# A change to a kernel

A Trainium2 kernel in raw Bass. Each change is traced through the code before it is run; then its result is given, and at the end why.

## The inputs

From the reference program:

~~~python
kernel_name = 'mk_adaln_d1_jaxref_r8_1b6c1e'
~~~

The reference program's inputs, by name, type and shape:

~~~text
L0_attn_hidden_states: float32 [2, 1024, 128]
L0_attn_W_in: float32 [512, 128]
L0_attn_W_x: float32 [40, 256]
L0_attn_W_dt: float32 [256, 8]
L0_attn_b_dt: float32 [256]
L0_attn_A_log: float32 [256, 16]
L0_attn_W_bc: float32 [32, 256]
L0_attn_W_zy: float32 [256, 256]
L0_attn_W_mix: float32 [256, 256]
L0_attn_D: float32 [256]
L0_attn_ln_gamma: float32 [256]
L0_attn_ln_beta: float32 [256]
L0_attn_W_out: float32 [128, 256]
L0_ffn_Ws1: float32 [128, 512]
L0_ffn_bs1: float32 [512]
L0_ffn_Ws2: float32 [256, 128]
L0_ffn_bs2: float32 [128]
L0_ffn_We1: float32 [12, 128, 768]
L0_ffn_be1: float32 [12, 768]
L0_ffn_We2: float32 [12, 384, 128]
L0_ffn_be2: float32 [12, 128]
L0_ffn_Wr: float32 [128, 12]
L0_ffn_br: float32 [12]
L0_c: float32 [2, 128]
L0_wmod: float32 [128, 768]
~~~

## The kernel

This version passes the check below. Parts that the changes do not touch are left out, as marked.

~~~python
import concourse.bass as bass
from concourse import mybir
from concourse.alu_op_type import AluOpType as ALU
from contextlib import ExitStack
import numpy as np
F32 = mybir.dt.float32
U32 = mybir.dt.uint32
ACT = mybir.ActivationFunctionType
AX = mybir.AxisListType
NB, L, DM = 2, 1024, 128
DI, NS, RK = 256, 16, 8
T = 256
NC = L // T
NT = T // 128
NTT = NB * NT
EV = 9
STEP = 0.99
EPS = 1e-5
NTILE = DI * NS // 128
NG = 8
UC = EV * NB
XW = DI + 2 * NS
NE, HR, HS = 12, 384, 256
TAU = 1.5
TOK = NB * T
def log1p_coefficients(degree):
    k = np.arange(degree + 1)
    at = 0.5 + 0.5 * np.cos(np.pi * (k + 0.5) / (degree + 1))
    fit = np.polynomial.chebyshev.Chebyshev.fit(at, np.log1p(at) / at, degree, domain=[0, 1])
    return [float(x) for x in fit.convert(kind=np.polynomial.polynomial.Polynomial).coef]
def adaln_block_kernel(nc, hidden, WinT, WxT, Wdt9, AlogS, WbcT, WzyT, WmixT, chanT, WoutT,
                       Ws1, bs1T, Ws2, bs2T, We1, be1T, We2, be2, Wr, br, cT, wmod, consts, out):
    ctx = ExitStack()
    with ctx:
        def sb(name, shape, dt=F32):
            return ctx.enter_context(nc.sbuf_tensor(name, shape, dt))
        def ps(name, shape):
            return ctx.enter_context(nc.psum_tensor(name, shape, F32))
        def sem(name):
            return ctx.enter_context(nc.semaphore(name))
        ident = sb("ident", [128, 128])
# ... lines 42 to 46 left out
        imix = sb("imix", [128, 2, DI])
        wbc = sb("wbc", [128, 2, 2 * NS])
# ... lines 49 to 65 left out
        X = sb("X", [128, NTT, DM])
# ... lines 67 to 70 left out
        delta = sb("delta", [128, NTT, DI])
        xm = sb("xm", [128, NTT, XW])
        decay = sb("decay", [128, NTILE, NB, T])
        yT = sb("yT", [128, NB, 2, T + 1])
# ... lines 75 to 77 left out
        xD = sb("xD", [128, NB, NT, DI])
        bcs = sb("bcs", [128, NT, 2, NS])
        sq = sb("sq", [128, NT, 2, NS])
        ss = sb("ss", [128, NT, 2])
        sdb = sb("sdb", [128, NT, 2])
        rn = sb("rn", [128, NT, 2])
        Bn = sb("Bn", [128, NT, NS])
        U = sb("U", [128, 4, NT, 8, 128])
        cexp = sb("cexp", [128, NT, NS, 32])
        crep = sb("crep", [128, NB, 4, T])
        hring = sb("hring", [128, 4, 4, T])
        gring = sb("gring", [128, 4, 4, T])
        yTs = sb("yTs", [128, 2, T])
        st = sb("st", [128, NTT, 6])
        mv = sb("mv", [128, NTT, 2])
        sd = sb("sd", [128, NTT])
# ... lines 94 to 98 left out
        yps = ps("yps", [128, 2, 512])
        mm = ps("mm", [128, 2, 512])
# ... lines 101 to 107 left out
        dt_exp = sem("dt_exp"); dt_relu = sem("dt_relu"); poly = sem("poly"); delta_ok = sem("delta_ok")
        drep_p = sem("drep_p"); drep_a = sem("drep_a"); dbank = sem("dbank"); decay_ok = sem("decay_ok")
        y_zero = sem("y_zero")
        mix_mm = sem("mix_mm"); bc_ok = sem("bc_ok"); m_step = sem("m_step"); bc_sd = sem("bc_sd")
        rn_ok = sem("rn_ok"); v_ok = sem("v_ok"); bn_ok = sem("bn_ok"); xd_ok = sem("xd_ok")
        cexp_ok = sem("cexp_ok"); crep_mm = sem("crep_mm"); crep_ok = sem("crep_ok")
        quarter = sem("quarter"); u_ok = sem("u_ok"); scanned = sem("scanned"); carried = sem("carried")
# ... lines 115 to 127 left out
        def alone(eng):
            eng.nop(nofuse=True)
# ... lines 130 to 143 left out
        NW = 14 + 2 + 2 + 2
        def geg(e):
            return hflat[:, (e % 2) * 1536:(e % 2) * 1536 + 1536].rearrange("p (k t) -> p k t", k=3)
        def actw(e):
            return gflat[:, (e % 2) * 1536:(e % 2) * 1536 + 1536].rearrange("p (k t) -> p k t", k=3)
# ... lines 149 to 161 left out
        def abank(n):
            return ups[:, n % 3, :]
        def gbank(n):
            return (ups[:, 3, :], yps[:, 0, :], yps[:, 1, :])[n % 3]
# ... lines 166 to 168 left out
            def load(dst, src, s=w_in):
                sp.dma_start(dst, src).then_inc(s, 16)
# ... lines 171 to 211 left out
        NFW = 3 + 2 * NE + 2
        @block.gpsimd
        def _(pool):
# ... lines 215 to 218 left out
            def multiply(u, b, first=False):
                for g in range(NG):
                    q = g // 2
                    if g == 0:
                        pool.wait_ge(crep_ok, u * 2 + 2)
                    pool.wait_ge(scanned, u * 16 + 2 * g + 2)
                    if not (first and g < 4):
                        pool.wait_ge(summed, u * 8 + g - 3)
                    nc.gpsimd.tensor_tensor(
                        gring[:, g % 4, :, :], hring[:, g % 4, :, :],
                        crep[:, b, q:q + 1, :].to_broadcast([128, 4, T]), ALU.mult).then_inc(g_ok, 1)
            with pool.Fori(0, NC) as c:
                pool.wait_ge(x_mid, c + 1)
                alone(pool)
                nc.gpsimd.memset(yT[:, :, :, :], 0.0).then_inc(y_zero, 1)
                pool.wait_ge(delta_ok, c + 1)
                alone(pool)
# ... lines 236 to 258 left out
        def _(act):
            A = nc.scalar.activation
            act.wait_ge(w_in, 16 * NW)
            A(silc[:, :], silc[:, :], ACT.Silu).then_inc(silu_c, 1)
            A(Aneg[:, :], Aneg[:, :], ACT.Exp).then_inc(a_exp, 1)
            def form(vu, b, first=False):
                act.wait_ge(bc_ok, vu + 1)
                A(sdb[:, :, :], ss[:, :, :], ACT.Sqrt).then_inc(bc_sd, 1)
                act.wait_ge(rn_ok, vu + 1)
                if first:
                    pass
                for tt in range(NT):
                    A(cexp[:, tt, :, :], bcs[:, tt, 1, :].rearrange("p (n o) -> p n o", o=1).to_broadcast([128, NS, 32]),
                      ACT.Copy, scale=rn[:, tt, 1:2]).then_inc(cexp_ok, 1)
                act.wait_ge(bn_ok, vu + 1)
                act.wait_ge(v_ok, vu + 1)
                for q in range(4):
                    if not first:
                        act.wait_ge(u_ok, vu * 16 + 4 * q - 12)
                    for n in range(4):
                        for tt in range(NT):
                            last = A(U[:, q, tt, :, 32 * n:32 * n + 32],
                                     v[:, b, tt, :].rearrange("p (k d) -> p k d", k=8),
                                     ACT.Copy, scale=Bn[:, tt, 4 * q + n:4 * q + n + 1])
                    last.then_inc(quarter, 1)
                    if q == 1:
                        act.wait_ge(crep_mm, vu + 1)
                        for k in range(2):
                            A(crep[:, b, 2 * k:2 * k + 2, :].rearrange("p q t -> p (q t)"), mm[:, k, :],
                              ACT.Copy).then_inc(crep_ok, 1)
            def normalise(w, b, last=False):
                for blk in range(2):
                    act.wait_ge(summed, w * 8 + 7 + blk)
                    A(yTs[:, blk, :], yps[:, blk, 0:T], ACT.Copy).then_inc(y_ev, 1)
                act.wait_ge(l_agg, w * 2 + 2)
                A(sd[:, 0:NT], mv[:, 0:NT, 1], ACT.Sqrt, bias=EPS).then_inc(l_sd, 1)
                act.wait_ge(n_T, w + 1)
                for blk in range(2):
                    src = mm[:, 1, blk * T:(blk + 1) * T]
                    if last:
                        A(yT[:, b, blk, 1:T + 1], src, ACT.Identity, bias=chan[:, blk, 1:2],
                          scale=chan[:, blk, 0:1]).then_inc(gy_ok, 1)
                    else:
                        A(gy[:, blk, :], src, ACT.Identity, bias=damp[:, blk, 1:2],
                          scale=damp[:, blk, 0:1]).then_inc(gy_ok, 1)
            with act.Fori(0, NC) as c:
                act.wait_ge(ln1_agg, c * NTT + NTT)
                A(sd[:, :], mv[:, :, 1], ACT.Sqrt, bias=EPS).then_inc(ln1_sd, 1)
                for k in range(2):
                    act.wait_ge(x_mm, c * 2 + k + 1)
                    A(xT[:, k, :], ups[:, k, :], ACT.Copy).then_inc(x_T, 1)
                act.wait_ge(setup_pool, 1)
                act.wait_ge(dl_mm, c + 1)
                A(dlow[0:RK, :], mm[0:RK, 1, :], ACT.Copy).then_inc(dl_sb, 1)
                act.wait_ge(dt_mm, c + 1)
                A(dabs, ups[:, 2:4, :].rearrange("p k t -> p (k t)"), ACT.Abs).then_inc(dt_abs, 1)
                act.wait_ge(dt_abs, c + 1)
                A(dexp_, dabs, ACT.Exp, scale=-1.0).then_inc(dt_exp, 1)
                A(drelu, ups[:, 2:4, :].rearrange("p k t -> p (k t)"), ACT.Relu).then_inc(dt_relu, 1)
                act.wait_ge(xm_mm, c + 1)
                A(xm[:, 0:2, :], mm[:, :, 0:XW], ACT.Copy).then_inc(xm_sb, 1)
                A(xm[:, 2:4, :], yps[:, :, 0:XW], ACT.Copy).then_inc(xm_sb, 1)
                act.wait_ge(delta_ok, c + 1)
                for k in range(2, 4):
                    A(drep[:, k, :, :, :],
                      delta[:, k, :].rearrange("p (k o d) -> p k o d", k=8, o=1).to_broadcast([128, 8, 4, 32]),
                      ACT.Copy).then_inc(drep_a, 1)
                act.wait_ge(a_neg, 1)
                for k in range(8):
# ... lines 328 to 331 left out
                                 scale=Aneg[:, tile:tile + 1])
                    last.then_inc(decay_ok, 1)
                form(c * UC, 0, first=True)
                form(c * UC + 1, 1)
                with act.Fori(0, EV - 1) as i:
                    u = c * UC + i * 2
                    normalise(u, 0)
                    form(u + 2, 0)
                    normalise(u + 1, 1)
                    form(u + 3, 1)
                normalise(c * UC + UC - 2, 0, last=True)
                normalise(c * UC + UC - 1, 1, last=True)
                for m in range(2):
                    act.wait_ge(z_mm, c * 2 + m + 1)
                    A(sT[:, m, :], ups[:, m, :], ACT.Silu).then_inc(z_silu, 1)
            act.wait_ge(fw_in, 16 * NFW)
            with act.Fori(0, NC) as c:
                act.wait_ge(f_agg, c * NTT + NTT)
                A(sd[:, :], mv[:, :, 1], ACT.Sqrt, bias=EPS).then_inc(f_sd, 1)
                act.wait_ge(r_dif, c + 1)
                A(er, dif, ACT.Exp).then_inc(r_e, 1)
                act.wait_ge(w_T, c + 1)
                A(wTs, mm[0:NE, 1, :], ACT.Copy).then_inc(w_Ts, 1)
                for e in range(NE + 1):
                    if e < NE:
                        act.wait_ge(wb_mm, c * NE + e + 1)
                        if e >= 2:
                            act.wait_ge(act_ok, c * NE + e - 1)
                        A(wbs[:, e % 2, :], mm[:, 1, :], ACT.Copy).then_inc(wb_sb, 1)
                    for k in range(3 if e < NE else 2):
                        n = 3 * e + k
# ... lines 363 to 365 left out
                        bias = be1s[:, e, 3 + k:4 + k] if e < NE else bs1s[:, 2 + k:3 + k]
                        A(gel[:, k, :], gbank(n), ACT.Gelu, bias=bias).then_inc(gelu, 1)
        @block.vector
        def _(dve):
            V = nc.vector
            dve.wait_ge(w_in, 16 * NW)
            V.tensor_scalar(imix[:, :, :], wxm[:, :, 0:DI], -1.0, None, ALU.mult).then_inc(setup_dve, 1)
            dve.wait_ge(setup_dve, 1)
            for k in range(2):
                V.tensor_tensor(imix[:, k, 128 * k:128 * k + 128], imix[:, k, 128 * k:128 * k + 128], ident[:, :],
                                ALU.add).then_inc(setup_dve, 1)
            V.tensor_scalar(damp[:, :, :], chan[:, :, :], STEP, None, ALU.mult).then_inc(setup_dve, 1)
            dve.sem_inc(x_mid, 1)
            dve.sem_inc(x_out, 1)
            dve.wait_ge(a_exp, 1)
            V.tensor_scalar(Aneg[:, :], Aneg[:, :], -1.0, None, ALU.mult).then_inc(a_neg, 1)
            dve.wait_ge(mod_mm, 1)
            V.tensor_copy(modT[:, :, :].rearrange("p k b -> p (k b)"), mm[:, 0, 0:6 * NB]).then_inc(mod_sb, 1)
            dve.wait_ge(mod_sb, 1)
            sgn, mag = modsg[:, 0, :], modsg[:, 1, :]
            flatm = modT[:, :, :].rearrange("p k b -> p (k b)")
            V.tensor_scalar(sgn, flatm, 0.0, 2.0, ALU.is_ge, ALU.mult).then_inc(gates, 1)
            V.tensor_scalar(mag, flatm, -1.0, None, ALU.mult).then_inc(gates, 1)
            dve.wait_ge(gates, 2)
            V.tensor_scalar(sgn, sgn, -1.0, None, ALU.add).then_inc(gates, 1)
            V.tensor_tensor(mag, mag, flatm, ALU.max).then_inc(gates, 1)
            dve.wait_ge(gates, 4)
            V.tensor_scalar(mag, mag, 0.25, None, ALU.max).then_inc(gates, 1)
            dve.wait_ge(gates, 5)
            V.tensor_tensor(mag, mag, sgn, ALU.mult).then_inc(gates, 1)
            dve.wait_ge(gates, 6)
            for k in (2, 5):
                V.tensor_copy(modT[:, k, :], mag[:, NB * k:NB * k + NB]).then_inc(gates, 1)
            for k in (1, 4):
                V.tensor_scalar(modT[:, k, :], modT[:, k, :], 1.0, None, ALU.add).then_inc(gates, 1)
            dve.wait_ge(gates, 10)
            def mixed(vu, b):
                row = slice(b * NT, (b + 1) * NT)
                dve.wait_ge(mix_mm, vu + 1)
                V.tensor_copy(bcs[:, :, :, :].rearrange("p t k n -> p t (k n)"), mm[:, :, DI:XW]).then_inc(m_step, 1)
                dve.wait_ge(m_step, vu * 3 + 1)
                V.tensor_tensor(sq[:, :, :, :], bcs[:, :, :, :], bcs[:, :, :, :], ALU.mult).then_inc(m_step, 1)
                dve.wait_ge(m_step, vu * 3 + 2)
                V.tensor_reduce(ss[:, :, :], sq[:, :, :, :], AX.X, ALU.add).then_inc(m_step, 1)
                dve.wait_ge(m_step, vu * 3 + 3)
                V.tensor_scalar(ss[:, :, :], ss[:, :, :], EPS * EPS, None, ALU.max).then_inc(bc_ok, 1)
                V.tensor_tensor(v[:, b, :, :], mm[:, :, 0:DI], delta[:, row, :], ALU.mult).then_inc(v_ok, 1)
                dve.wait_ge(bc_sd, vu + 1)
                V.reciprocal(rn[:, :, :], sdb[:, :, :]).then_inc(rn_ok, 1)
                dve.wait_ge(rn_ok, vu + 1)
                V.tensor_tensor(Bn[:, :, :], bcs[:, :, 0, :], rn[:, :, 0:1].to_broadcast([128, NT, NS]),
                                ALU.mult).then_inc(bn_ok, 1)
                V.tensor_tensor(xD[:, b, :, :], mm[:, :, 0:DI],
                                Dbc[:, :].rearrange("p (o d) -> p o d", o=1).to_broadcast([128, NT, DI]),
                                ALU.mult).then_inc(xd_ok, 1)
            def layer_norm(w, b):
                dve.wait_ge(y_t, w + 1)
                for tt in range(NT):
                    V.bn_stats(st[:, tt, :], mm[:, 0, tt * DI:(tt + 1) * DI]).then_inc(l_stat, 1)
                for tt in range(NT):
                    dve.wait_ge(l_stat, w * 2 + 1 + tt)
                    alone(dve)
                    V.bn_aggr(mv[:, tt, :], st[:, tt, :]).then_inc(l_agg, 1)
                dve.wait_ge(l_sd, w + 1)
                V.reciprocal(rs[:, 0:NT], sd[:, 0:NT]).then_inc(l_rs, 1)
                dve.wait_ge(l_rs, w + 1)
                for tt in range(NT):
                    V.tensor_scalar(nrm[:, tt, :], mm[:, 0, tt * DI:(tt + 1) * DI], mv[:, tt, 0:1], rs[:, tt:tt + 1],
                                    ALU.subtract, ALU.mult).then_inc(l_n, 1)
            def update(w, b, i, last=False):
                V.tensor_scalar(yT[:, b, :, 0], ylast[:, i + 1, b, :] if last else ylast[:, bass.ds(i + 1, 1), b, :].rearrange("p o k -> p (o k)"), 1.0, None, ALU.mult).then_inc(y_head, 1)
                dve.wait_ge(gy_ok, w * 2 + 2)
                if last:
                    dve.wait_ge(y_head, w + 1)
                    V.tensor_scalar(ylast[:, i + 1, b, :], yT[:, b, :, T], 1.0, None, ALU.mult).then_inc(y_tail, 1)
                else:
                    V.scalar_tensor_tensor(yT[:, b, :, 1:T + 1], yT[:, b, :, 1:T + 1], 1.0 - STEP, gy[:, :, :],
                                           ALU.mult, ALU.add).then_inc(y_new, 1)
            def keep(w, b, i, nth):
                dve.wait_ge(y_new, nth)
                V.tensor_scalar(ylast[:, bass.ds(i + 1, 1), b, :].rearrange("p o k -> p (o k)"), yT[:, b, :, T], 1.0, None, ALU.mult).then_inc(y_tail, 1)
            def scans(u, b, i, static, first=False, after=None):
                def car(t0, t1):
                    if static:
                        return hcar[:, i, b, t0:t1]
                    return hcar[:, bass.ds(i, 1), b, t0:t1].rearrange("p o k -> p (o k)")
                def carry(g):
                    dve.wait_ge(scanned, u * 16 + 2 * g + 2)
                    V.tensor_scalar(car(4 * g, 4 * g + 4), hring[:, g % 4, :, T - 1], 1.0, None, ALU.mult).then_inc(carried, 1)
                for g in range(NG):
                    for k in range(2):
                        dve.wait_ge(u_ok, u * 16 + 2 * g + k + 1)
                        if k == 0 and not (first and g < 4):
                            dve.wait_ge(g_ok, u * 8 + g - 3)
                        for j in (2 * k, 2 * k + 1):
                            tile = 4 * g + j
                            last = V.tensor_tensor_scan(
                                hring[:, g % 4, j, :], decay[:, tile, b, :],
                                ups[:, (2 * g + k) % 4, (j % 2) * T:(j % 2 + 1) * T],
                                car(tile, tile + 1), ALU.mult, ALU.add)
                        last.then_inc(scanned, 1)
                    if g >= 1:
                        carry(g - 1)
                    if after and g in after:
                        after[g]()
                carry(NG - 1)
            with dve.Fori(0, NC) as c:
                dve.wait_ge(x_in, c * 32 + 32)
                for k in range(NTT):
                    V.bn_stats(st[:, k, :], X[:, k, :]).then_inc(ln1_stat, 1)
                for k in range(NTT):
                    dve.wait_ge(ln1_stat, c * NTT + k + 1)
                    alone(dve)
                    V.bn_aggr(mv[:, k, :], st[:, k, :]).then_inc(ln1_agg, 1)
                dve.wait_ge(ln1_sd, c + 1)
                V.reciprocal(rs[:, :], sd[:, :]).then_inc(ln1_rs, 1)
                dve.wait_ge(ln1_rs, c + 1)
                for k in range(NTT):
# ... lines 484 to 490 left out
                dve.wait_ge(dt_exp, c + 1)
                V.tensor_scalar(dpoly, dexp_, coef[-1], None, ALU.mult).then_inc(poly, 1)
                for k, a in enumerate(coef[-2::-1]):
                    dve.wait_ge(poly, c * 10 + k + 1)
                    V.scalar_tensor_tensor(dpoly, dpoly, a, dexp_, ALU.add, ALU.mult).then_inc(poly, 1)
                dve.wait_ge(poly, c * 10 + 10)
                dve.wait_ge(dt_relu, c + 1)
                V.tensor_tensor(delta[:, :, :].rearrange("p k d -> p (k d)"), dpoly, drelu, ALU.add).then_inc(delta_ok, 1)
                dve.wait_ge(decay_ok, c * 8 + 8)
                mixed(c * UC, 0)
                scans(c * UC, 0, 0, True, first=True, after={5: lambda: mixed(c * UC + 1, 1)})
                with dve.Fori(0, EV - 1) as i:
                    u = c * UC + i * 2
                    n = c * (UC - 2) + i * 2
                    def upd(w, b, nth):
                        def go():
                            update(w, b, i)
                            keep(w, b, i, nth)
                        return go
                    scans(u + 1, 1, i, False, after={2: lambda: layer_norm(u, 0), 4: upd(u, 0, n + 1),
                                                     5: lambda: mixed(u + 2, 0)})
                    scans(u + 2, 0, i + 1, False, after={2: lambda: layer_norm(u + 1, 1), 4: upd(u + 1, 1, n + 2),
                                                         5: lambda: mixed(u + 3, 1)})
                w = c * UC + UC - 2
                scans(w + 1, 1, EV - 1, True, after={2: lambda: layer_norm(w, 0),
                                                     4: lambda: update(w, 0, EV - 1, last=True)})
                layer_norm(w + 1, 1)
                update(w + 1, 1, EV - 1, last=True)
                dve.wait_ge(z_silu, c * 2 + 2)
                V.tensor_tensor(sT[:, :, :].rearrange("p k (b t) -> p k b t", b=NB),
                                sT[:, :, :].rearrange("p k (b t) -> p k b t", b=NB),
                                yT[:, :, :, 1:T + 1].rearrange("p b k t -> p k b t"), ALU.mult).then_inc(s_ok, 1)
                dve.wait_ge(o_mm, c + 1)
                for b in range(NB):
                    V.tensor_scalar(xT[:, 0, b * T:(b + 1) * T], ups[:, 2, b * T:(b + 1) * T], modT[:, 2, b:b + 1],
                                    None, ALU.mult).then_inc(o_sc, 1)
                dve.wait_ge(o_t, c + 1)
                V.tensor_tensor(xmid[:, bass.ds(c, 1), :, :].rearrange("p o k d -> p (o k d)"),
                                ups[:, 3, :], X[:, :, :].rearrange("p k d -> p (k d)"), ALU.add).then_inc(x_mid, 1)
            with dve.Fori(0, NC) as c:
# ... lines 531 to 534 left out
                for k in range(NTT):
                    dve.wait_ge(f_stat, c * NTT + k + 1)
                    alone(dve)
                    V.bn_aggr(mv[:, k, :], st[:, k, :]).then_inc(f_agg, 1)
                dve.wait_ge(f_sd, c + 1)
                V.reciprocal(rs[:, :], sd[:, :]).then_inc(f_rs, 1)
                dve.wait_ge(f_rs, c + 1)
                for k in range(NTT):
# ... lines 543 to 577 left out
                for e in range(NE + 1):
                    for k in range(3 if e < NE else 2):
# ... lines 580 to 584 left out
                        dst = geg(e)[:, k, :] if e < NE else shg[:, k, :]
                        V.scalar_tensor_tensor(dst, abank(n), bias, gel[:, k, :], ALU.add, ALU.mult).then_inc(geglu, 1)
                dve.wait_ge(f_mm, c + 1)
                for b in range(NB):
# ... lines 589 to 594 left out
        def _(pe):
            MM = nc.tensor.matmul
            TR = nc.tensor.transpose
            pe.wait_ge(w_in, 16 * NW)
            pe.wait_ge(silu_c, 1)
            for k in range(6):
                last = MM(mm[:, 0, NB * k:NB * k + NB], wmods[:, DM * k:DM * k + DM], silc[:, :], start=True, stop=True)
            last.then_inc(mod_mm, 1)
            def mix(vu, b, first=False):
                for tt in range(NT):
                    MM(mm[:, tt, 0:XW], ident[:, :], xm[:, b * NT + tt, :], start=True, stop=False)
                    for k in range(2):
                        MM(mm[:, tt, 0:DI], yT[:, b, k, 1 + 128 * tt:129 + 128 * tt], imix[:, k, :], start=False, stop=False)
                    for k in range(2):
                        last = MM(mm[:, tt, DI:XW], yT[:, b, k, 128 * tt:128 * tt + 128], wbc[:, k, :],
                                  start=False, stop=(k == 1))
                last.then_inc(mix_mm, 1)
            def rep_c(vu, b):
                pe.wait_ge(cexp_ok, vu * 2 + 2)
                pe.wait_ge(v_ok, vu + 1)
                pe.wait_ge(xd_ok, vu + 1)
                for q in range(4):
                    for tt in range(NT):
                        last = TR(mm[:, q // 2, (q % 2) * T + 128 * tt:(q % 2) * T + 128 * tt + 128],
                                  cexp[:, tt, 4 * q:4 * q + 4, :].rearrange("p n d -> p (n d)"), ident[:, :])
                last.then_inc(crep_mm, 1)
            def start_y(u, b, first=False):
                if not first:
                    pe.wait_ge(y_ev, u * 2)
                pe.wait_ge(xd_ok, u + 1)
                for blk in range(2):
                    for tt in range(NT):
                        MM(yps[:, blk, 128 * tt:128 * tt + 128], xD[:, b, tt, 128 * blk:128 * blk + 128], ident[:, :],
                           start=(tt == 0), stop=False, skip_group_check=True)
            def reduce(u, g):
                pe.wait_ge(g_ok, u * 8 + g + 1)
                for j in range(4):
                    last = MM(yps[32 * j:32 * j + 32, g % 2, 0:T], sel[:, :], gring[:, g % 4, j, :],
                              start=False, stop=(g // 2 == 3), skip_group_check=True)
                last.then_inc(summed, 1)
            def inputs(u, g, first=False):
                q, blk = g // 2, g % 2
                for k in range(2):
                    if k == 0 and blk == 0:
                        pe.wait_ge(quarter, u * 4 + q + 1)
                    if not (first and g < 2):
                        pe.wait_ge(scanned, u * 16 + 2 * g + k - 3)
                    for j in (2 * k, 2 * k + 1):
                        for tt in range(NT):
                            last = TR(ups[:, (2 * g + k) % 4, (j % 2) * T + 128 * tt:(j % 2) * T + 128 * tt + 128],
                                      U[:, q, tt, 4 * blk + j, :], ident[:, :])
                    last.then_inc(u_ok, 1)
            def back_y(w):
                pe.wait_ge(y_ev, w * 2 + 2)
                for tt in range(NT):
                    for blk in range(2):
                        last = TR(mm[:, 0, tt * DI + 128 * blk:tt * DI + 128 * blk + 128],
                                  yTs[:, blk, 128 * tt:128 * tt + 128], ident[:, :])
                last.then_inc(y_t, 1)
            def forth_n(w):
                pe.wait_ge(l_n, w * 2 + 2)
                for blk in range(2):
                    for tt in range(NT):
                        last = TR(mm[:, 1, blk * T + 128 * tt:blk * T + 128 * tt + 128],
                                  nrm[:, tt, 128 * blk:128 * blk + 128], ident[:, :])
                last.then_inc(n_T, 1)
            def slot(u, b, first=False, prev=True, after=None):
                for g in range(NG):
                    inputs(u, g, first)
                    if g < 2:
                        if prev:
                            reduce(u - 1, 6 + g)
                    else:
                        if g == 2:
                            start_y(u, b, first)
                        reduce(u, g - 2)
                    if after and g in after:
                        after[g]()
            with pe.Fori(0, NC) as c:
                pe.wait_ge(ln1_n, c * NTT + NTT)
                if True:
# ... lines 676 to 680 left out
                for k in range(2):
                    MM(ups[:, k, :], winT[:, 128 * k:128 * k + 128], hT[:, :], start=True, stop=True).then_inc(x_mm, 1)
                pe.wait_ge(x_T, c * 2 + 2)
                for k in range(2):
# ... lines 685 to 711 left out
                pe.wait_ge(decay_ok, c * 8 + 8)
                def mix1():
                    pe.wait_ge(crep_ok, c * UC * 2 + 2)
                    mix(c * UC + 1, 1)
                slot(c * UC, 0, first=True, prev=False, after={4: mix1, 6: lambda: rep_c(c * UC + 1, 1)})
                with pe.Fori(0, EV - 1) as i:
                    u = c * UC + i * 2
                    n = c * (UC - 2) + i * 2
                    def chain(w, b, nth):
                        def back():
                            pe.wait_ge(crep_ok, w * 2 + 4)
                            back_y(w)
                        def forth():
                            forth_n(w)
                        def again():
                            pe.wait_ge(y_new, nth)
                            pe.wait_ge(y_head, w + 1)
                            mix(w + 2, b)
                        return {1: back, 3: forth, 4: again, 6: lambda: rep_c(w + 2, b)}
                    slot(u + 1, 1, after=chain(u, 0, n + 1))
                    slot(u + 2, 0, after=chain(u + 1, 1, n + 2))
                w = c * UC + UC - 2
                def back_last():
                    pe.wait_ge(crep_ok, w * 2 + 4)
                    back_y(w)
                slot(w + 1, 1, after={1: back_last, 3: lambda: forth_n(w)})
                reduce(w + 1, 6)
                reduce(w + 1, 7)
                pe.wait_ge(gy_ok, w * 2 + 2)
                back_y(w + 1)
                forth_n(w + 1)
                pe.wait_ge(gy_ok, w * 2 + 4)
                pe.wait_ge(y_head, w + 2)
                for m in range(2):
# ... lines 746 to 763 left out
            with pe.Fori(0, NC) as c:
# ... lines 765 to 780 left out
                NN = 3 * NE + 2
                def up(e):
                    for k in range(3 if e < NE else 2):
                        n = 3 * e + k
                        if n >= 3:
                            pe.wait_ge(geglu, c * NN + n - 2)
                        wa = we1[:, e, 128 * k:128 * k + 128] if e < NE else ws1[:, 128 * k:128 * k + 128]
                        wg = we1[:, e, HR + 128 * k:HR + 128 * k + 128] if e < NE else \
                            ws1[:, HS + 128 * k:HS + 128 * k + 128]
                        MM(abank(n), wa, hT[:, :], start=True, stop=True)
                        MM(gbank(n), wg, hT[:, :], start=True, stop=True).then_inc(ag_mm, 1)
# ... lines 792 to 823 left out
_SHAPE = (NB, L, DM)
def kernel(**inputs):
# ... lines 826 to 831 left out
    consts = _np.concatenate([eye, _np.tile(_np.eye(32, dtype=_np.float32), (4, 1)),
                              _np.tile(_np.arange(NE, dtype=_np.float32), (128, 1))], axis=1)
# ... lines 834 to 845 left out
    for name, x in lay.items():
        x = _np.ascontiguousarray(x)
        arrays[f"in_{name}"] = x
        args.append(nc.dram_tensor(f"in_{name}", x.shape, _mybir.dt.from_np(x.dtype), kind="ExternalInput").ap())
    args.append(nc.dram_tensor("out_0", _SHAPE, _mybir.dt.float32, kind="ExternalOutput").ap())
# ... lines 851 to 854 left out
~~~

## The check

Each version is built for the chip and then run in the instruction-level simulator with its race detector on. The run must end, and the outputs must be finite and agree with the reference within bounds. A version can fail by a data race, a semaphore race, a deadlock, NaN or inf, wrong values, a read of memory that it has not written, or a refusal by the build. The simulator fills memory that was never written with NaN and refuses most reads of bytes that still belong to an earlier tile.

## Change 1, to the kernel above

~~~diff
--- before.py
+++ after.py
@@ -23,6 +23,7 @@
 NE, HR, HS = 12, 384, 256
 TAU = 1.5
 TOK = NB * T
+PLACE = dict(D_STATS=5, D_NORM=6, D_UPDATE=8, D_NORMS=10, D_INPUTS=11)
 def log1p_coefficients(degree):
     k = np.arange(degree + 1)
     at = 0.5 + 0.5 * np.cos(np.pi * (k + 0.5) / (degree + 1))
@@ -81,7 +82,7 @@
         ss = sb("ss", [128, NT, 2])
         sdb = sb("sdb", [128, NT, 2])
         rn = sb("rn", [128, NT, 2])
-        Bn = sb("Bn", [128, NT, NS])
+        Bn = sb("Bn", [128, NB, NT, NS])
         U = sb("U", [128, 4, NT, 8, 128])
         cexp = sb("cexp", [128, NT, NS, 32])
         crep = sb("crep", [128, NB, 4, T])
@@ -108,7 +109,7 @@
         dt_exp = sem("dt_exp"); dt_relu = sem("dt_relu"); poly = sem("poly"); delta_ok = sem("delta_ok")
         drep_p = sem("drep_p"); drep_a = sem("drep_a"); dbank = sem("dbank"); decay_ok = sem("decay_ok")
         y_zero = sem("y_zero")
-        mix_mm = sem("mix_mm"); bc_ok = sem("bc_ok"); m_step = sem("m_step"); bc_sd = sem("bc_sd")
+        mix_mm = sem("mix_mm"); bc_mm = sem("bc_mm"); bc_ok = sem("bc_ok"); m_step = sem("m_step"); bc_sd = sem("bc_sd")
         rn_ok = sem("rn_ok"); v_ok = sem("v_ok"); bn_ok = sem("bn_ok"); xd_ok = sem("xd_ok")
         cexp_ok = sem("cexp_ok"); crep_mm = sem("crep_mm"); crep_ok = sem("crep_ok")
         quarter = sem("quarter"); u_ok = sem("u_ok"); scanned = sem("scanned"); carried = sem("carried")
@@ -261,37 +262,52 @@
             act.wait_ge(w_in, 16 * NW)
             A(silc[:, :], silc[:, :], ACT.Silu).then_inc(silu_c, 1)
             A(Aneg[:, :], Aneg[:, :], ACT.Exp).then_inc(a_exp, 1)
+            def v_times_b(vu, b, h, first=False):
+                q = h // 2
+                if h == 0:
+                    act.wait_ge(bn_ok, vu + 1)
+                    act.wait_ge(v_ok, vu + 1)
+                if not first and h % 2 == 0:
+                    act.wait_ge(u_ok, vu * 16 + 4 * q - 12)
+                for n in (2 * (h % 2), 2 * (h % 2) + 1):
+                    for tt in range(NT):
+                        last = A(U[:, q, tt, :, 32 * n:32 * n + 32],
+                                 v[:, b, tt, :].rearrange("p (k d) -> p k d", k=8),
+                                 ACT.Copy, scale=Bn[:, b, tt, 4 * q + n:4 * q + n + 1])
+                if h % 2:
+                    last.then_inc(quarter, 1)
             def form(vu, b, first=False):
                 act.wait_ge(bc_ok, vu + 1)
                 A(sdb[:, :, :], ss[:, :, :], ACT.Sqrt).then_inc(bc_sd, 1)
-                act.wait_ge(rn_ok, vu + 1)
-                if first:
-                    pass
+                v_times_b(vu, b, 0, first)
+                v_times_b(vu, b, 1, first)
                 for tt in range(NT):
                     A(cexp[:, tt, :, :], bcs[:, tt, 1, :].rearrange("p (n o) -> p n o", o=1).to_broadcast([128, NS, 32]),
                       ACT.Copy, scale=rn[:, tt, 1:2]).then_inc(cexp_ok, 1)
-                act.wait_ge(bn_ok, vu + 1)
-                act.wait_ge(v_ok, vu + 1)
-                for q in range(4):
-                    if not first:
-                        act.wait_ge(u_ok, vu * 16 + 4 * q - 12)
-                    for n in range(4):
-                        for tt in range(NT):
-                            last = A(U[:, q, tt, :, 32 * n:32 * n + 32],
-                                     v[:, b, tt, :].rearrange("p (k d) -> p k d", k=8),
-                                     ACT.Copy, scale=Bn[:, tt, 4 * q + n:4 * q + n + 1])
-                    last.then_inc(quarter, 1)
-                    if q == 1:
-                        act.wait_ge(crep_mm, vu + 1)
-                        for k in range(2):
-                            A(crep[:, b, 2 * k:2 * k + 2, :].rearrange("p q t -> p (q t)"), mm[:, k, :],
-                              ACT.Copy).then_inc(crep_ok, 1)
-            def normalise(w, b, last=False):
-                for blk in range(2):
-                    act.wait_ge(summed, w * 8 + 7 + blk)
-                    A(yTs[:, blk, :], yps[:, blk, 0:T], ACT.Copy).then_inc(y_ev, 1)
-                act.wait_ge(l_agg, w * 2 + 2)
-                A(sd[:, 0:NT], mv[:, 0:NT, 1], ACT.Sqrt, bias=EPS).then_inc(l_sd, 1)
+                v_times_b(vu, b, 2, first)
+                v_times_b(vu, b, 3, first)
+                act.wait_ge(crep_mm, vu + 1)
+                for k in range(2):
+                    A(crep[:, b, 2 * k:2 * k + 2, :].rearrange("p q t -> p (q t)"), mm[:, k, :],
+                      ACT.Copy).then_inc(crep_ok, 1)
+            def slot(u, b, norm=True, last=False, nxt=True, first=False):
+                w, o = u - 1, 1 - b
+                if norm:
+                    for blk in range(2):
+                        act.wait_ge(summed, w * 8 + 7 + blk)
+                        A(yTs[:, blk, :], yps[:, blk, 0:T], ACT.Copy).then_inc(y_ev, 1)
+                v_times_b(u, b, 4, first)
+                if norm:
+                    act.wait_ge(l_agg, w * 2 + 2)
+                    A(sd[:, 0:NT], mv[:, 0:NT, 1], ACT.Sqrt, bias=EPS).then_inc(l_sd, 1)
+                v_times_b(u, b, 5, first)
+                if norm:
+                    evac_norm(w, o, last)
+                v_times_b(u, b, 6, first)
+                v_times_b(u, b, 7, first)
+                if nxt:
+                    form(u + 1, o)
+            def evac_norm(w, b, last=False):
                 act.wait_ge(n_T, w + 1)
                 for blk in range(2):
                     src = mm[:, 1, blk * T:(blk + 1) * T]
@@ -332,15 +348,19 @@
                                  scale=Aneg[:, tile:tile + 1])
                     last.then_inc(decay_ok, 1)
                 form(c * UC, 0, first=True)
-                form(c * UC + 1, 1)
+                slot(c * UC, 0, norm=False, first=True)
                 with act.Fori(0, EV - 1) as i:
                     u = c * UC + i * 2
-                    normalise(u, 0)
-                    form(u + 2, 0)
-                    normalise(u + 1, 1)
-                    form(u + 3, 1)
-                normalise(c * UC + UC - 2, 0, last=True)
-                normalise(c * UC + UC - 1, 1, last=True)
+                    slot(u + 1, 1)
+                    slot(u + 2, 0)
+                w = c * UC + UC - 2
+                slot(w + 1, 1, last=True, nxt=False)
+                for blk in range(2):
+                    act.wait_ge(summed, (w + 1) * 8 + 7 + blk)
+                    A(yTs[:, blk, :], yps[:, blk, 0:T], ACT.Copy).then_inc(y_ev, 1)
+                act.wait_ge(l_agg, (w + 1) * 2 + 2)
+                A(sd[:, 0:NT], mv[:, 0:NT, 1], ACT.Sqrt, bias=EPS).then_inc(l_sd, 1)
+                evac_norm(w + 1, 1, last=True)
                 for m in range(2):
                     act.wait_ge(z_mm, c * 2 + m + 1)
                     A(sT[:, m, :], ups[:, m, :], ACT.Silu).then_inc(z_silu, 1)
@@ -399,9 +419,8 @@
             for k in (1, 4):
                 V.tensor_scalar(modT[:, k, :], modT[:, k, :], 1.0, None, ALU.add).then_inc(gates, 1)
             dve.wait_ge(gates, 10)
-            def mixed(vu, b):
-                row = slice(b * NT, (b + 1) * NT)
-                dve.wait_ge(mix_mm, vu + 1)
+            def norms(vu, b):
+                dve.wait_ge(bc_mm, vu + 1)
                 V.tensor_copy(bcs[:, :, :, :].rearrange("p t k n -> p t (k n)"), mm[:, :, DI:XW]).then_inc(m_step, 1)
                 dve.wait_ge(m_step, vu * 3 + 1)
                 V.tensor_tensor(sq[:, :, :, :], bcs[:, :, :, :], bcs[:, :, :, :], ALU.mult).then_inc(m_step, 1)
@@ -409,16 +428,19 @@
                 V.tensor_reduce(ss[:, :, :], sq[:, :, :, :], AX.X, ALU.add).then_inc(m_step, 1)
                 dve.wait_ge(m_step, vu * 3 + 3)
                 V.tensor_scalar(ss[:, :, :], ss[:, :, :], EPS * EPS, None, ALU.max).then_inc(bc_ok, 1)
-                V.tensor_tensor(v[:, b, :, :], mm[:, :, 0:DI], delta[:, row, :], ALU.mult).then_inc(v_ok, 1)
+            def inputs(vu, b):
+                row = slice(b * NT, (b + 1) * NT)
                 dve.wait_ge(bc_sd, vu + 1)
                 V.reciprocal(rn[:, :, :], sdb[:, :, :]).then_inc(rn_ok, 1)
                 dve.wait_ge(rn_ok, vu + 1)
-                V.tensor_tensor(Bn[:, :, :], bcs[:, :, 0, :], rn[:, :, 0:1].to_broadcast([128, NT, NS]),
+                V.tensor_tensor(Bn[:, b, :, :], bcs[:, :, 0, :], rn[:, :, 0:1].to_broadcast([128, NT, NS]),
                                 ALU.mult).then_inc(bn_ok, 1)
+                dve.wait_ge(mix_mm, vu + 1)
+                V.tensor_tensor(v[:, b, :, :], mm[:, :, 0:DI], delta[:, row, :], ALU.mult).then_inc(v_ok, 1)
                 V.tensor_tensor(xD[:, b, :, :], mm[:, :, 0:DI],
                                 Dbc[:, :].rearrange("p (o d) -> p o d", o=1).to_broadcast([128, NT, DI]),
                                 ALU.mult).then_inc(xd_ok, 1)
-            def layer_norm(w, b):
+            def stats(w):
                 dve.wait_ge(y_t, w + 1)
                 for tt in range(NT):
                     V.bn_stats(st[:, tt, :], mm[:, 0, tt * DI:(tt + 1) * DI]).then_inc(l_stat, 1)
@@ -426,6 +448,7 @@
                     dve.wait_ge(l_stat, w * 2 + 1 + tt)
                     alone(dve)
                     V.bn_aggr(mv[:, tt, :], st[:, tt, :]).then_inc(l_agg, 1)
+            def normalise(w):
                 dve.wait_ge(l_sd, w + 1)
                 V.reciprocal(rs[:, 0:NT], sd[:, 0:NT]).then_inc(l_rs, 1)
                 dve.wait_ge(l_rs, w + 1)
@@ -444,6 +467,8 @@
             def keep(w, b, i, nth):
                 dve.wait_ge(y_new, nth)
                 V.tensor_scalar(ylast[:, bass.ds(i + 1, 1), b, :].rearrange("p o k -> p (o k)"), yT[:, b, :, T], 1.0, None, ALU.mult).then_inc(y_tail, 1)
+            def at(**steps):
+                return {PLACE[k]: f for k, f in steps.items()}
             def scans(u, b, i, static, first=False, after=None):
                 def car(t0, t1):
                     if static:
@@ -464,10 +489,13 @@
                                 ups[:, (2 * g + k) % 4, (j % 2) * T:(j % 2 + 1) * T],
                                 car(tile, tile + 1), ALU.mult, ALU.add)
                         last.then_inc(scanned, 1)
-                    if g >= 1:
-                        carry(g - 1)
-                    if after and g in after:
-                        after[g]()
+                        if k == 0:
+                            if g >= 1:
+                                carry(g - 1)
+                            if after and 2 * g in after:
+                                after[2 * g]()
+                    if after and 2 * g + 1 in after:
+                        after[2 * g + 1]()
                 carry(NG - 1)
             with dve.Fori(0, NC) as c:
                 dve.wait_ge(x_in, c * 32 + 32)
@@ -497,8 +525,9 @@
                 dve.wait_ge(dt_relu, c + 1)
                 V.tensor_tensor(delta[:, :, :].rearrange("p k d -> p (k d)"), dpoly, drelu, ALU.add).then_inc(delta_ok, 1)
                 dve.wait_ge(decay_ok, c * 8 + 8)
-                mixed(c * UC, 0)
-                scans(c * UC, 0, 0, True, first=True, after={5: lambda: mixed(c * UC + 1, 1)})
+                norms(c * UC, 0)
+                inputs(c * UC, 0)
+                scans(c * UC, 0, 0, True, first=True, after=at(D_NORMS=lambda: norms(c * UC + 1, 1), D_INPUTS=lambda: inputs(c * UC + 1, 1)))
                 with dve.Fori(0, EV - 1) as i:
                     u = c * UC + i * 2
                     n = c * (UC - 2) + i * 2
@@ -507,14 +536,18 @@
                             update(w, b, i)
                             keep(w, b, i, nth)
                         return go
-                    scans(u + 1, 1, i, False, after={2: lambda: layer_norm(u, 0), 4: upd(u, 0, n + 1),
-                                                     5: lambda: mixed(u + 2, 0)})
-                    scans(u + 2, 0, i + 1, False, after={2: lambda: layer_norm(u + 1, 1), 4: upd(u + 1, 1, n + 2),
-                                                         5: lambda: mixed(u + 3, 1)})
+                    scans(u + 1, 1, i, False, after=at(
+                        D_STATS=lambda: stats(u), D_NORM=lambda: normalise(u), D_UPDATE=upd(u, 0, n + 1),
+                        D_NORMS=lambda: norms(u + 2, 0), D_INPUTS=lambda: inputs(u + 2, 0)))
+                    scans(u + 2, 0, i + 1, False, after=at(
+                        D_STATS=lambda: stats(u + 1), D_NORM=lambda: normalise(u + 1), D_UPDATE=upd(u + 1, 1, n + 2),
+                        D_NORMS=lambda: norms(u + 3, 1), D_INPUTS=lambda: inputs(u + 3, 1)))
                 w = c * UC + UC - 2
-                scans(w + 1, 1, EV - 1, True, after={2: lambda: layer_norm(w, 0),
-                                                     4: lambda: update(w, 0, EV - 1, last=True)})
-                layer_norm(w + 1, 1)
+                scans(w + 1, 1, EV - 1, True, after=at(
+                    D_STATS=lambda: stats(w), D_NORM=lambda: normalise(w),
+                    D_UPDATE=lambda: update(w, 0, EV - 1, last=True)))
+                stats(w + 1)
+                normalise(w + 1)
                 update(w + 1, 1, EV - 1, last=True)
                 dve.wait_ge(z_silu, c * 2 + 2)
                 V.tensor_tensor(sT[:, :, :].rearrange("p k (b t) -> p k b t", b=NB),
@@ -600,15 +633,23 @@
             for k in range(6):
                 last = MM(mm[:, 0, NB * k:NB * k + NB], wmods[:, DM * k:DM * k + DM], silc[:, :], start=True, stop=True)
             last.then_inc(mod_mm, 1)
-            def mix(vu, b, first=False):
+            def mix_x(vu, b, tt):
+                MM(mm[:, tt, 0:XW], ident[:, :], xm[:, b * NT + tt, :], start=True, stop=False)
+            def mix_y(vu, b):
                 for tt in range(NT):
-                    MM(mm[:, tt, 0:XW], ident[:, :], xm[:, b * NT + tt, :], start=True, stop=False)
-                    for k in range(2):
-                        MM(mm[:, tt, 0:DI], yT[:, b, k, 1 + 128 * tt:129 + 128 * tt], imix[:, k, :], start=False, stop=False)
                     for k in range(2):
                         last = MM(mm[:, tt, DI:XW], yT[:, b, k, 128 * tt:128 * tt + 128], wbc[:, k, :],
+                                  start=False, stop=False)
+                last.then_inc(bc_mm, 1)
+                for tt in range(NT):
+                    for k in range(2):
+                        last = MM(mm[:, tt, 0:DI], yT[:, b, k, 1 + 128 * tt:129 + 128 * tt], imix[:, k, :],
                                   start=False, stop=(k == 1))
                 last.then_inc(mix_mm, 1)
+            def mix(vu, b):
+                for tt in range(NT):
+                    mix_x(vu, b, tt)
+                mix_y(vu, b)
             def rep_c(vu, b):
                 pe.wait_ge(cexp_ok, vu * 2 + 2)
                 pe.wait_ge(v_ok, vu + 1)
@@ -658,9 +699,11 @@
                         last = TR(mm[:, 1, blk * T + 128 * tt:blk * T + 128 * tt + 128],
                                   nrm[:, tt, 128 * blk:128 * blk + 128], ident[:, :])
                 last.then_inc(n_T, 1)
-            def slot(u, b, first=False, prev=True, after=None):
+            def slot(u, b, after, first=False, prev=True):
                 for g in range(NG):
                     inputs(u, g, first)
+                    for f in after.get((g, 0), ()):
+                        f()
                     if g < 2:
                         if prev:
                             reduce(u - 1, 6 + g)
@@ -668,8 +711,8 @@
                         if g == 2:
                             start_y(u, b, first)
                         reduce(u, g - 2)
-                    if after and g in after:
-                        after[g]()
+                    for f in after.get((g, 1), ()):
+                        f()
             with pe.Fori(0, NC) as c:
                 pe.wait_ge(ln1_n, c * NTT + NTT)
                 if True:
@@ -713,7 +756,7 @@
                 def mix1():
                     pe.wait_ge(crep_ok, c * UC * 2 + 2)
                     mix(c * UC + 1, 1)
-                slot(c * UC, 0, first=True, prev=False, after={4: mix1, 6: lambda: rep_c(c * UC + 1, 1)})
+                slot(c * UC, 0, {(4, 1): [mix1], (6, 1): [lambda: rep_c(c * UC + 1, 1)]}, first=True, prev=False)
                 with pe.Fori(0, EV - 1) as i:
                     u = c * UC + i * 2
                     n = c * (UC - 2) + i * 2
@@ -723,18 +766,21 @@
                             back_y(w)
                         def forth():
                             forth_n(w)
+                            mix_x(w + 2, b, 0)
                         def again():
+                            pe.wait_ge(gy_ok, w * 2 + 2)
+                            mix_x(w + 2, b, 1)
                             pe.wait_ge(y_new, nth)
                             pe.wait_ge(y_head, w + 1)
-                            mix(w + 2, b)
-                        return {1: back, 3: forth, 4: again, 6: lambda: rep_c(w + 2, b)}
-                    slot(u + 1, 1, after=chain(u, 0, n + 1))
-                    slot(u + 2, 0, after=chain(u + 1, 1, n + 2))
+                            mix_y(w + 2, b)
+                        return {(1, 1): [back], (3, 0): [forth], (4, 0): [again], (6, 1): [lambda: rep_c(w + 2, b)]}
+                    slot(u + 1, 1, chain(u, 0, n + 1))
+                    slot(u + 2, 0, chain(u + 1, 1, n + 2))
                 w = c * UC + UC - 2
                 def back_last():
                     pe.wait_ge(crep_ok, w * 2 + 4)
                     back_y(w)
-                slot(w + 1, 1, after={1: back_last, 3: lambda: forth_n(w)})
+                slot(w + 1, 1, {(1, 1): [back_last], (3, 0): [lambda: forth_n(w)]})
                 reduce(w + 1, 6)
                 reduce(w + 1, 7)
                 pe.wait_ge(gy_ok, w * 2 + 2)
~~~

### Trace

1. Hunks in order.
- `PLACE`: half-group positions for DVE callbacks: stats 5, normalise 6, update 8, norms 10, inputs 11.
- `Bn` gains a batch axis; new semaphore `bc_mm`.
- ACT: `form` is cut into `v_times_b` halves h=0..7; h 0..3, `cexp`, `crep` stay in `form`; h 4..7 move into a new `slot`; the wait on `rn_ok` goes; `normalise` is spread over `slot` and `evac_norm`; the loop and tail call these.
- DVE: `mixed` becomes `norms` (waits `bc_mm`, reads `mm[:, :, DI:XW]`) and `inputs` (waits `mix_mm`, reads `mm[:, :, 0:DI]`); `layer_norm` becomes `stats` and `normalise`; `carry(g-1)` moves after k=0.
- PE: `mix` becomes `mix_x` and `mix_y`; `bc_mm` is raised after the B/C matmuls, `mix_mm` after the `0:DI` matmuls; `slot` gets hooks (g,0) and (g,1); `mix_x(.,0)` joins `forth`, `mix_x(.,1)` joins `again` behind `gy_ok`.

2. Geometry. `mm` is [128, 2, 512] fp32, so `mm[:, tt, :]` is 2 KiB per partition: one bank for each tt. DI=256, XW=288. Columns 0:256 and 256:288 of `mm[:, tt]` lie in the same bank, on all four quadrants. `Bn` grows from 128 to 256 bytes per partition; no sum is needed. Its writer `Bn[:, b, :, :]` in `inputs` precedes the reads through `bn_ok >= vu+1` at h=0.

3. Is the `bc_mm` read ordered against the rest of `mix_y`? PE, for vu=0:
- two `mix_x` matmuls write `mm[:, tt, 0:288]`;
- four matmuls write `mm[:, tt, DI:XW]`, then `last.then_inc(bc_mm, 1)`: `bc_mm` = 1;
- with no wait between, four more write `mm[:, tt, 0:DI]`, tt = 0, 0, 1, 1, then `mix_mm` = 1.

DVE `norms(0, 0)`: `dve.wait_ge(bc_mm, vu + 1)` passes at 1, then `V.tensor_copy(bcs..., mm[:, :, DI:XW])` reads banks 0 and 1. In the old `mixed` this copy stood behind `mix_mm`, after every matmul. Now nothing makes the four `0:DI` matmuls wait for `m_step`, and nothing makes the copy wait for `mix_mm`; that wait comes only in `inputs`, later on DVE. The Trainium skill, page "PSUM — Partial Sum Buffer", states that a TensorE write and a VectorE read in one bank and quadrant collide even at disjoint columns, and that the guard must be per bank. The bytes are disjoint, the banks are shared, and no semaphore links the two. This is an unordered pair on a PSUM bank.

4. Which call meets it first? The PE's first `mix` of a chunk sits in lines 685 to 711, which are left out. The printed `mix1` is enough: at (4,1) of `slot(0)` it waits `crep_ok >= 2` and runs `mix(1, 1)`; `bc_mm` rises to 2, and DVE `norms(1, 1)` at position 10 (g=5, k=0) waits `bc_mm >= 2` only. Could an earlier DVE wait order it? Before position 10 DVE waits `u_ok >= 11`, raised by `inputs(0, 5)` k=0, which PE issues after `mix1`. The same page says matmuls complete in program order, so here the copy is ordered after all of `mix_y`. In the loop, `again` is at (4,0), also before `inputs(u, 5)`, so it is closed likewise. This corrects step 3: the pair is open only where `norms` runs outside `scans`.

5. That place is `norms(c * UC, 0)`, directly after `dve.wait_ge(decay_ok, c * 8 + 8)`. Its wait `bc_mm >= 1` needs one `mix_y` before `mix1`; since `mix1` is vu=1 and the diff touches no hidden line, the vu=0 call goes through `mix`, the only unchanged name. Does `decay_ok >= 8` order DVE after that call's last matmul? `decay_ok` is raised by ACT in the k loop; ACT's printed waits there are `xm_mm`, `delta_ok`, `a_neg`, none on `mix_mm`. Lines 328 to 331 are left out. The printed `pe.wait_ge(decay_ok, c * 8 + 8)` follows the hidden block, so the first `mix` and `rep_c` precede it. ACT's hidden wait plausibly concerns `dbank`; whether those PE increments follow the `mix` is not shown. On the printed lines, the only link from this `mix_y` to the copy is `bc_mm`, which fires four matmuls early. The pair stays open for c=0, vu=0.

6. `mix_x(w+2, b, 0)` in `forth` writes bank 0 with `start=True`. The last readers of bank 0 are `stats(w)` and `normalise(w)` on DVE; `forth_n` waits `l_n >= w*2+2` first (w=0: 2; last loop trip w=15: 32). Closed. `forth_n` writes bank 1 only, and `mix_x(w+2, b, 0)` opens the bank 0 group after it. `mix_x(.,1)` writes bank 1 after `gy_ok >= w*2+2`, both `evac_norm` reads done. No other matmul touches `mm` before `mix_y`, and each bank still opens with one `start=True`.

7. Removed `rn_ok` wait on ACT: `cexp` reads `rn` and `bcs`. It now follows `bn_ok >= vu+1`, whose instruction DVE issues after `dve.wait_ge(rn_ok, vu + 1)`. That covers the read. Rewriting `bcs` and `rn` for vu+1 comes after `bc_mm`, which follows `rep_c(vu)` and its `cexp_ok` wait.

8. Deadlock, slot u=1, w=0. PE (1,1) `back_y(0)` needs `crep_ok >= 4` from `form(1)` and `y_ev >= 2`, which needs `summed >= 8` from `reduce(0,7)` at g=1, issued just before. DVE position 5 needs `u_ok` through g=2 and `y_t`: given. ACT h=4 waits `u_ok >= 16+8-12 = 12`, long passed, then `l_agg >= 2`, Sqrt, and DVE `normalise` at position 6 needs `u_ok >= 23`, from `inputs(1,3)`, issued before `forth`. `inputs(1,3)` k=1 waits `scanned >= 20`, from g=1. `inputs(1,4)` needs `quarter >= 7`, from h=5, before `evac_norm`. `again` needs `y_new` from position 8, which needs `u_ok >= 25`, from `inputs(1,4)`, already issued, and `g_ok >= 9`, which needs `summed >= 5`. `form(2)` h=2 waits `u_ok >= 24`, passed. `rep_c(2)` at (6,1) needs `cexp_ok`, `xd_ok` from position 11, needing `u_ok >= 28`, issued at g=5. No cycle appears. Each unit still raises `quarter` 4 times, `y_ev` 2, `l_sd` 1, `gy_ok` 2: 18 units per chunk on each engine.

9. `carry(g-1)` after k=0 waits `scanned >= u*16+2g`, raised in the previous group; `hring[:, (g-1)%4]` is not rewritten until g+3. No new hazard there.

10. Weighing. Counts and the steady loop close. One item stays open: in the first unit of chunk 0 the DVE copy of `mm[:, :, DI:XW]` is released by `bc_mm` while PE still writes `mm[:, tt, 0:DI]` in the same banks, with no printed line ordering them. It is met before any scan. A pass needs a hidden ordering through `decay_ok` or a detector that ignores disjoint columns. The forecast is a data race as a PSUM bank conflict.

Verdict before the run: it fails with a data race (chance of passing: 36 in 100).

### Result

The version failed with a data race.

~~~text
PsumBankConflict: PSUM bank conflict (core 0): DVE READ(mm) and the earlier PE WRITE(mm) both use PSUM bank 6, partitions 0-31, and nothing orders them: the earlier instruction is PE instruction #66 and engine DVE is only synchronized with PE instructions through #64.
Prior Instruction I-2918 :  PE Matmult out=[dt.float32@mm_set:[[1024, 128], [1, 256]]] in=[dt.float32@imix_set+256:[[512, 128], [1, 256]], dt.float32@yT_set+258:[[1028, 128], [1, 128]]] start_tensor_calc=False stop_tensor_calc=True tile_size=(128, 128) tile_position=(0, 0) 
Current Instruction I-1389 : DVE TensorCopy wait:S[bc_mm]>=R[DVE_tmp_1386] out=[dt.float32@bcs_set:[[64, 128], [1, 64]]] in=[dt.float32@mm_set+256:[[1024, 128], [512, 2], [1, 32]]]  update:S[m_step]++1
~~~

## Why change 1 failed

Another version passed the same check. Against the failing version (the hunks that bear on the fault; one other is left out):

~~~diff
--- before.py
+++ after.py
@@ -421,7 +421,7 @@
             dve.wait_ge(gates, 10)
             def norms(vu, b):
                 dve.wait_ge(bc_mm, vu + 1)
-                V.tensor_copy(bcs[:, :, :, :].rearrange("p t k n -> p t (k n)"), mm[:, :, DI:XW]).then_inc(m_step, 1)
+                V.tensor_copy(bcs[:, :, :, :].rearrange("p t k n -> p (t k n)"), mm[:, 1, 0:NT * 2 * NS]).then_inc(m_step, 1)
                 dve.wait_ge(m_step, vu * 3 + 1)
                 V.tensor_tensor(sq[:, :, :, :], bcs[:, :, :, :], bcs[:, :, :, :], ALU.mult).then_inc(m_step, 1)
                 dve.wait_ge(m_step, vu * 3 + 2)
@@ -436,8 +436,8 @@
                 V.tensor_tensor(Bn[:, b, :, :], bcs[:, :, 0, :], rn[:, :, 0:1].to_broadcast([128, NT, NS]),
                                 ALU.mult).then_inc(bn_ok, 1)
                 dve.wait_ge(mix_mm, vu + 1)
-                V.tensor_tensor(v[:, b, :, :], mm[:, :, 0:DI], delta[:, row, :], ALU.mult).then_inc(v_ok, 1)
-                V.tensor_tensor(xD[:, b, :, :], mm[:, :, 0:DI],
+                V.tensor_tensor(v[:, b, :, :], mm[:, 0, :].rearrange("p (t d) -> p t d", t=NT), delta[:, row, :], ALU.mult).then_inc(v_ok, 1)
+                V.tensor_tensor(xD[:, b, :, :], mm[:, 0, :].rearrange("p (t d) -> p t d", t=NT),
                                 Dbc[:, :].rearrange("p (o d) -> p o d", o=1).to_broadcast([128, NT, DI]),
                                 ALU.mult).then_inc(xd_ok, 1)
             def stats(w):
@@ -633,22 +633,28 @@
             for k in range(6):
                 last = MM(mm[:, 0, NB * k:NB * k + NB], wmods[:, DM * k:DM * k + DM], silc[:, :], start=True, stop=True)
             last.then_inc(mod_mm, 1)
-            def mix_x(vu, b, tt):
-                MM(mm[:, tt, 0:XW], ident[:, :], xm[:, b * NT + tt, :], start=True, stop=False)
+            def mix_x(b):
+                for tt in range(NT):
+                    MM(mm[:, 0, tt * DI:(tt + 1) * DI], ident[:, :], xm[:, b * NT + tt, 0:DI], start=(tt == 0),
+                       stop=False, skip_group_check=True)
+            def mix_bc(b):
+                for tt in range(NT):
+                    MM(mm[:, 1, 2 * NS * tt:2 * NS * (tt + 1)], ident[:, :], xm[:, b * NT + tt, DI:XW],
+                       start=(tt == 0), stop=False, skip_group_check=True)
             def mix_y(vu, b):
                 for tt in range(NT):
                     for k in range(2):
-                        last = MM(mm[:, tt, DI:XW], yT[:, b, k, 128 * tt:128 * tt + 128], wbc[:, k, :],
-                                  start=False, stop=False)
+                        last = MM(mm[:, 1, 2 * NS * tt:2 * NS * (tt + 1)], yT[:, b, k, 128 * tt:128 * tt + 128],
+                                  wbc[:, k, :], start=False, stop=(k == 1), skip_group_check=True)
                 last.then_inc(bc_mm, 1)
                 for tt in range(NT):
                     for k in range(2):
-                        last = MM(mm[:, tt, 0:DI], yT[:, b, k, 1 + 128 * tt:129 + 128 * tt], imix[:, k, :],
-                                  start=False, stop=(k == 1))
+                        last = MM(mm[:, 0, tt * DI:(tt + 1) * DI], yT[:, b, k, 1 + 128 * tt:129 + 128 * tt],
+                                  imix[:, k, :], start=False, stop=(k == 1), skip_group_check=True)
                 last.then_inc(mix_mm, 1)
             def mix(vu, b):
-                for tt in range(NT):
-                    mix_x(vu, b, tt)
+                mix_x(b)
+                mix_bc(b)
                 mix_y(vu, b)
             def rep_c(vu, b):
                 pe.wait_ge(cexp_ok, vu * 2 + 2)
~~~

The DVE copy `V.tensor_copy(bcs..., mm[:, :, DI:XW])` in `norms` now waits on `bc_mm`, which `mix_y` raises after its four B/C matmuls. Four more matmuls then write `mm[:, tt, 0:DI]` with no wait. Each `mm[:, tt, :]` is 512 fp32, one 2 KiB bank, so columns 0:256 and 256:288 share it.

The message fits this order. DVE is synchronized through PE #64, likely the matmul that raises `bc_mm`. #66 is two later: tt=0, k=1 (`imix_set+256`, `stop_tensor_calc=True`), the last write into `mm[:, 0]`, bank 6. `yT_set+258` = 257 + 1 gives b=0.

The deciding rule comes from the message and from the Trainium skill, page "PSUM — Partial Sum Buffer": two engines on one bank and quadrant must be ordered, even at disjoint columns. In the kernel before the change, `dve.wait_ge(mix_mm, vu + 1)` held this copy behind every matmul.

The repair cures the fault. B/C now accumulate in `mm[:, 1, 0:64]` and the `0:DI` products of both tt in `mm[:, 0, :]`. The copy reads only `mm[:, 1]`, whose last write raises `bc_mm`, while the reads of `mm[:, 0]` stay behind `mix_mm`. Each bank keeps a single `start=(tt == 0)`.

A chip could be harmed too, whenever the copy overlaps those matmuls in time: that page says an overlap raises `PSUM_COLLISION` and colliding reads return wrong data.

The trace in hindsight. Step 3 decided it: it named the copy behind `bc_mm` and the `0:DI` matmuls in the same bank. Step 4's closing of the calls inside `scans` holds in the code: `u_ok >= u*16+11` comes from `inputs(u, 5)`, issued after `mix_y`. Step 5 rested on left-out lines, both for the vu=0 `mix` and for ACT's wait before `decay_ok`. The message settles both doubts of step 10: DVE is synchronized only through #64, and the detector reports by bank at disjoint columns. The b=0 offset agrees with the `norms(c * UC, 0)` call, likely c=0. Step 8's deadlock count was not run for this version; the printed hunks of the passing version change no wait, but one of its hunks is left out.

To carry over. When a semaphore increment is moved earlier in a run of matmuls so that DVE or ACT can read PSUM sooner, list the banks that the remaining matmuls still write and compare them with the banks of the released read; disjoint columns of one bank do not separate them.
